# A change to a kernel

A Trainium2 kernel in raw Bass. Each change is traced through the code before it is run; then its result is given, and at the end why.

## The inputs

The reference program's inputs, by name, type and shape:

~~~text
x: float32 [32, 256, 256]
ctx_512: float32 [32, 77, 128]
L0_attn_W_theta: float32 [64, 256]
L0_attn_W_phi: float32 [64, 256]
L0_attn_W_g: float32 [256, 256]
L0_xattn_Wq: float32 [256, 1024]
L0_xattn_Wk: float32 [128, 1024]
L0_xattn_Wv: float32 [128, 1024]
L0_xattn_Wo: float32 [1024, 256]
L0_xattn_bo: float32 [256]
L0_ffn_router_indices: int32 [512, 2]
L0_ffn_routing_weights: float32 [512, 8]
L0_ffn_gate_up_proj: float32 [8, 256, 512]
L0_ffn_gate_up_proj_bias: float32 [8, 512]
L0_ffn_down_proj: float32 [8, 256, 256]
L0_ffn_down_proj_bias: float32 [8, 256]
L1_attn_Wq: float32 [256, 256]
L1_attn_Wk: float32 [256, 256]
L1_attn_Wv: float32 [256, 256]
L1_attn_Wg: float32 [256, 256]
L1_attn_Wgt: float32 [256, 16]
L1_attn_Wo: float32 [256, 256]
L1_xattn_Wq: float32 [256, 256]
L1_xattn_bq: float32 [256]
L1_xattn_Wk: float32 [128, 256]
L1_xattn_bk: float32 [256]
L1_xattn_Wv: float32 [128, 256]
L1_xattn_bv: float32 [256]
L1_ffn_gate_weight: float32 [8, 256]
L1_ffn_ln_gamma: float32 [256]
L1_ffn_ln_beta: float32 [256]
L1_ffn_wi: float32 [8, 256, 1024]
L1_ffn_wo: float32 [8, 1024, 256]
L1_ffn_conf_w1: float32 [128, 256]
L1_ffn_conf_b1: float32 [128]
L1_ffn_conf_w2: float32 [1, 128]
L1_ffn_conf_b2: float32 [1]
L1_ffn_comp_w: float32 [1, 256]
L1_ffn_comp_b: float32 [1]
~~~

## The kernel

This version passes the check below. Parts that the changes do not touch are left out, as marked.

~~~python
from contextlib import ExitStack
import concourse.bass as bass
from concourse import mybir
ALU = mybir.AluOpType
ACT = mybir.ActivationFunctionType
AX = mybir.AxisListType
F32 = mybir.dt.float32
BF16 = mybir.dt.bfloat16
I32 = mybir.dt.int32
P = 128
B, T, D = 32, 256, 256
# ... lines 12 to 20 stand in the diff
        def psum(name, shape):
            return ctx.enter_context(nc.psum_tensor("A_" + name, shape, F32))
        def sem(name):
            return ctx.enter_context(nc.semaphore("A_" + name))
# ... lines 25 to 58 stand in the diff
            def copy_x(p, i, first):
                if not first:
                    pool.wait_ge(uT_done, p - 1)
                for c in range(2):
                    nc.gpsimd.tensor_copy(xn[:, i, c], res[:, p * 2 + c]).then_inc(xn_ready, 1)
            router.numbers(nc).then_inc(numbers, 1)
            for p in range(2):
                pool.wait_ge(x_loaded, 16 * p + 16)
                copy_x(p, p, True)
            with pool.Fori(1, NP // 2) as j:
                for i in range(2):
                    pool.wait_ge(x_loaded, j * 32 + (i + 1) * 16)
# ... lines 71 to 88 stand in the diff
            def transpose_theta(p):
                pe.wait_ge(tp_ready, p + 1)
                for t in range(NT):
# ... lines 92 to 97 stand in the diff
                                                start=t == 0, stop=t == NT - 1)
                last.then_inc(uT_done, 1)
            def transpose_u(p):
                pe.wait_ge(uT_ready, p + 1)
                pe.wait_ge(tT_ready, p + 1)
                for k in range(KD):
                    last = nc.tensor.transpose(ps_ut[:, k * L2:(k + 1) * L2], uT[:, k * P:(k + 1) * P], ident[:])
                last.then_inc(u_done, 1)
            def v_mm(p):
                pe.wait_ge(u_ready, p + 1)
                for k in range(KD):
                    last = nc.tensor.matmul(ps_v[:, 0:D], u[:, k], g_w[:, k], start=k == 0, stop=k == KD - 1)
                last.then_inc(v_done, 1)
            def out_mm(p, i):
                pe.wait_ge(v_ready, p + 1)
                pe.wait_ge(out_added, p)
                for t in range(NT):
                    for c in range(2):
# ... lines 116 to 142 stand in the diff
            v_mm(NP - 1)
# ... lines 144 to 153 stand in the diff
            def copy_uT(p):
                act.wait_ge(uT_done, p + 1)
                nc.scalar.activation(uT[:], ps_uT[:, 0:D], ACT.Copy).then_inc(uT_ready, 1)
            def copy_u(p):
                act.wait_ge(u_done, p + 1)
                nc.scalar.activation(u[:].rearrange("p k l -> p (k l)"), ps_ut[:, 0:KD * L2], ACT.Copy).then_inc(u_ready, 1)
            def copy_v(p):
                act.wait_ge(v_done, p + 1)
# ... lines 162 to 172 stand in the diff
                step(j * 2 + 2, 0)
            copy_theta(NP - 1, 1)
            copy_uT(NP - 1)
            copy_u(NP - 1)
            copy_v(NP - 1)
        @block.vector
        def _(dve):
            def copy_tp(p):
                dve.wait_ge(tp_done, p + 1)
                nc.vector.tensor_copy(tp[:], ps_tp[:]).then_inc(tp_ready, 1)
# ... lines 183 to 196 left out
def cross_attention_weights(nc, ctx, inner):
    shapes = {"wq": [P, KD, inner], "wk": [P, inner], "wv": [P, inner], "wo": [P, inner // P, D], "bo": [P, D]}
    w = {k: ctx.enter_context(nc.sbuf_tensor("B_" + k, shape, F32)) for k, shape in shapes.items()}
    return w, ctx.enter_context(nc.semaphore("B_w_loaded"))
def load_cross_attention_weights(sp, w, w_loaded, i):
    sp.dma_start(w["wq"][:], i["L0_xattn_Wq"].rearrange("(k p) n -> p k n", p=P)).then_inc(w_loaded, 16)
    sp.dma_start(w["wk"][:], i["L0_xattn_Wk"]).then_inc(w_loaded, 16)
    sp.dma_start(w["wv"][:], i["L0_xattn_Wv"]).then_inc(w_loaded, 16)
    sp.dma_start(w["wo"][:], i["L0_xattn_Wo"].rearrange("(k p) n -> p k n", p=P)).then_inc(w_loaded, 16)
    sp.dma_start(w["bo"][:], i["L0_xattn_bo"].rearrange("(a n) -> a n", a=1).partition_broadcast(P)).then_inc(w_loaded, 16)
def cross_attention(nc, res, ident, half, eps, ctxT, ctx_loaded, w, w_loaded):
    H, HD, S = 16, 64, ctxT.shape[2]
    INNER = H * HD
    MT = INNER // P
    Q = 4
    HQ = H // Q
    KB = 3
    G = 32
    U = T // (2 * G)
    GROUPS = [range(0, 3), range(3, 6), range(6, 8)]
    NQ = MT // 2
    with ExitStack() as ctx:
        def sb(name, shape, dt=F32):
            return ctx.enter_context(nc.sbuf_tensor("B_" + name, shape, dt))
        def psum(name, shape):
            return ctx.enter_context(nc.psum_tensor("B_" + name, shape, F32))
        wq, wk, wv, wo, bo = (w[k] for k in ("wq", "wk", "wv", "wo", "bo"))
# ... lines 224 to 227 left out
        xn = sb("xn", [P, NT, D])
        xT = sb("xT", [P, KD, T])
        qT = sb("qT", [P, MT, T])
        ctx_k = sb("ctx_k", [P, 2, S])
        ctx_v = sb("ctx_v", [P, KB * G])
        kT = sb("kT", [P, MT, 2, S])
        v = sb("v", [P, 2, KB, HQ, HD])
        mx = sb("mx", [P, 2, 2 * HQ])
        prob = sb("prob", [P, 2, 2, HQ, KB * G])
        rsum = sb("rsum", [P, U, 2 * HQ])
        rinv = sb("rinv", [P, U, 2 * HQ])
        pT = sb("pT", [P, KB, 2, 2 * U, 2, G])
        oT = sb("oT", [P, MT, T])
        ps_s = [psum(f"ps_s{i}", [P, 2, 512]) for i in range(2)]
        ps_m = psum("ps_m", [P, 4, 512])
        def sem(name):
            return ctx.enter_context(nc.semaphore("B_" + name))
        stats, stats_seen, aggr, var_eps, rstd_ready, xn_ready, resid_ready, ctxk_ready, ctxv_ready, pads_ready, seen = map(
            sem, "stats stats_seen aggr var_eps rstd_ready xn_ready resid_ready ctxk_ready ctxv_ready pads_ready seen".split())
        s_done, av_done, q_done, k_done, v_done, xT_done, w_done = map(
# ... lines 248 to 255 stand in the diff
            def norm_scale(b):
                pool.wait_ge(aggr, b + 1)
                nc.gpsimd.tensor_tensor(veps[:], mv[:, :, 1], eps[:], ALU.add).then_inc(var_eps, 1)
                pool.wait_ge(var_eps, b + 1)
                nc.gpsimd.tensor_tensor(rstd[:], veps[:], half[:], ALU.pow).then_inc(rstd_ready, 1)
            def keep_residual(b):
                pool.wait_ge(xn_ready, b + 1)
# ... lines 263 to 265 left out
            def stage_keys(j, b, first=False):
                if not first:
                    pool.wait_ge(k_done, j * 3)
                    pool.sem_inc(seen)
                nc.gpsimd.tensor_copy(ctx_k[:], ctxT[:, b:b + 2] if first else ctxT[:, bass.ds(b, 2)]).then_inc(ctxk_ready, 1)
            def stage_values(b, first=False):
                if not first:
                    pool.wait_ge(v_done, b * 2)
                    pool.sem_inc(seen)
                nc.gpsimd.tensor_copy(ctx_v[:, 0:S], ctxT[:, b]).then_inc(ctxv_ready, 1)
# ... lines 276 to 280 left out
            nc.gpsimd.memset(prob[:], 0.0).then_inc(pads_ready, 1)
# ... lines 282 to 292 left out
        def _(pe):
            def transpose_x(b, bank):
                pe.wait_ge(xn_ready, b + 1)
                for k in range(KD):
                    for t in range(NT):
                        last = nc.tensor.transpose(ps_m[:, bank, k * T + t * P:k * T + (t + 1) * P],
                                                   xn[:, t, k * P:(k + 1) * P], ident[:])
                last.then_inc(xT_done, 1)
# ... lines 301 to 305 left out
            def project_q(n, bank):
                for i in range(2):
                    m = 2 * n + i
                    for k in range(KD):
                        last = nc.tensor.matmul(ps_m[:, bank, i * T:(i + 1) * T], wq[:, k, m * P:(m + 1) * P], xT[:, k],
                                                start=k == 0, stop=k == KD - 1)
                last.then_inc(q_done, 1)
            def project_v(kb, bank, col, last):
                for q in range(Q):
                    mm = nc.tensor.matmul(ps_m[q * G:(q + 1) * G, bank, col:col + HQ * HD], ctx_v[:, kb * G:(kb + 1) * G],
# ... lines 316 to 330 stand in the diff
                        for q in range(Q):
                            for c in range(2):
                                rows = slice(c * HD, (c + 1) * HD)
                                last = nc.tensor.matmul(ps_s[u % 2][q * G:(q + 1) * G, c, col:col + S],
                                                        qT[rows, r * Q + q, (2 * u + g) * G:(2 * u + g + 1) * G],
                                                        kT[rows, r * Q + q, par], start=True, stop=True)
                last.then_inc(s_done, 1)
            def values(b, par):
                pe.wait_ge(pT_ready, b * U + U)
                pe.wait_ge(v_ready, b * 2 + 2)
                for r in range(2):
                    for kb in range(KB):
                        for q in range(Q):
                            rows = slice(q * G, (q + 1) * G)
                            for c in range(2):
                                last = nc.tensor.matmul(ps_m[c * HD:(c + 1) * HD, q, r * T:(r + 1) * T], v[rows, par, kb, 2 * r + c],
# ... lines 347 to 354 stand in the diff
            def project_values(b, prev):
                pe.wait_ge(ctxv_ready, b + 1)
                if prev:
                    pe.wait_ge(res_ready, b * 2 - 3)
                project_v(0, 0, 0, False)
                project_v(1, 0, HQ * HD, True)
                if prev:
                    pe.wait_ge(res_ready, b * 2 - 2)
                project_v(2, 1, 0, True)
            def project_keys(j):
                pe.wait_ge(ctxk_ready, j + 1)
                project_k(0, 3)
                pe.wait_ge(xT_ready, j * 2 + 1)
# ... lines 368 to 370 left out
            def project_queries(b, keys):
                pe.wait_ge(xT_ready, b + 1)
                for n in range(NQ):
                    if n >= 2:
                        pe.wait_ge(q_ready, b * NQ + (n - 1))
# ... lines 376 to 405 stand in the diff
                project_k(g, g)
            transpose_x(0, 3)
            pe.wait_ge(k_ready, 3)
            pe.wait_ge(xT_ready, 1)
# ... lines 410 to 412 left out
                project_q(n, 2 + n % 2)
            project_values(0, False)
            pe.wait_ge(q_ready, NQ)
# ... lines 416 to 428 stand in the diff
        def _(act):
            def exponential(b, u):
                p = prob[:, u % 2].rearrange("p g h k -> p (g h) k")[:, :, 0:S]
                act.wait_ge(sub_ready, b * U + u + 1)
                nc.scalar.activation(p, p, ACT.Exp, scale=HD ** -0.5).then_inc(exp_ready, 1)
            def copy_k(j, g, bank):
                ms = GROUPS[g]
                act.wait_ge(k_done, j * 3 + (g + 1))
                nc.scalar.activation(kT[:, ms[0]:ms[-1] + 1].rearrange("p m b s -> p (m b s)"), ps_m[:, bank, 0:len(ms) * 2 * S],
                                     ACT.Copy).then_inc(k_ready, 1)
# ... lines 439 to 443 left out
            def copy_x(b, bank):
                act.wait_ge(xT_done, b + 1)
                nc.scalar.activation(xT[:].rearrange("p k t -> p (k t)"), ps_m[:, bank], ACT.Copy).then_inc(xT_ready, 1)
            def copy_v(b, par, bank0, bank1):
                act.wait_ge(v_done, b * 2 + 1)
                nc.scalar.activation(v[:, par, 0:2].rearrange("p a h d -> p (a h d)"), ps_m[:, bank0], ACT.Copy).then_inc(v_ready, 1)
                act.wait_ge(v_done, b * 2 + 2)
                nc.scalar.activation(v[:, par, 2].rearrange("p h d -> p (h d)"), ps_m[:, bank1, 0:HQ * HD], ACT.Copy)\
                    .then_inc(v_ready, 1)
            def copy_oT(b):
                act.wait_ge(av_done, b + 1)
                for r in range(2):
                    nc.scalar.activation(oT[:, 4 * r:4 * r + 4], ps_m[:, :, r * T:(r + 1) * T], ACT.Copy).then_inc(oT_ready, 1)
            def body(b, par, prev=True, keys=None, more=True):
                nb = b + 1
                if prev:
# ... lines 460 to 471 stand in the diff
                    copy_q(nb)
                    copy_v(nb, 1 - par, 0, 1)
                    exponential(nb, 0)
            for g in range(3):
                copy_k(0, g, g)
            copy_x(0, 3)
# ... lines 478 to 489 left out
        def _(dve):
            def norm_stats(b):
                for t in range(NT):
                    last = nc.vector.bn_stats(st[:, t], res[:, b, t])
                last.then_inc(stats, 1)
                dve.wait_ge(stats, b + 1)
                dve.sem_inc(stats_seen)
                for t in range(NT):
                    last = nc.vector.bn_aggr(mv[:, t], st[:, t])
                last.then_inc(aggr, 1)
            def norm_apply(b):
                dve.wait_ge(rstd_ready, b + 1)
                dve.wait_ge(xT_done, b)
                dve.wait_ge(resid_ready, b)
                for t in range(NT):
                    last = nc.vector.tensor_scalar(xn[:, t], res[:, b, t], mv[:, t, 0:1], rstd[:, t:t + 1],
                                                   ALU.subtract, ALU.mult)
                last.then_inc(xn_ready, 1)
            def shift(b, u):
                sc = ps_s[u % 2][:, :, 0:HQ * S].rearrange("p g (h k) -> p g h k", k=S)
                m = mx[:, u % 2].rearrange("p (g h) -> p g h", g=2)
                dve.wait_ge(s_done, b * U + u + 1)
                nc.vector.tensor_reduce(m, sc, AX.X, ALU.max).then_inc(max_ready, 1)
                dve.wait_ge(max_ready, b * U + u + 1)
                nc.vector.tensor_tensor(prob[:, u % 2, :, :, 0:S], sc, m.unsqueeze(3).to_broadcast([P, 2, HQ, S]),
                                        ALU.subtract).then_inc(sub_ready, 1)
            def normalise(b, u, first=False):
                p = prob[:, u % 2].rearrange("p g h k -> p (g h) k")[:, :, 0:S]
                dve.wait_ge(exp_ready, b * U + u + 1)
                nc.vector.tensor_reduce(rsum[:, u], p, AX.X, ALU.add).then_inc(sum_ready, 1)
                dve.wait_ge(sum_ready, b * U + u + 1)
                nc.vector.reciprocal(rinv[:, u], rsum[:, u]).then_inc(inv_ready, 1)
                dve.wait_ge(inv_ready, b * U + u + 1)
                nc.vector.tensor_tensor(p, p, rinv[:, u].unsqueeze(2).to_broadcast([P, 2 * HQ, S]), ALU.mult).then_inc(prob_ready, 1)
                dve.wait_ge(prob_ready, b * U + u + 1)
                if not first:
                    dve.wait_ge(av_done, b)
                for c in range(2):
                    last = nc.vector.transpose(pT[:, :, c, 2 * u:2 * u + 2].rearrange("p a g r j -> p (g r) a j"),
                                               prob[:, u % 2, c].rearrange("p h (a j) -> p h a j", j=G))
                last.then_inc(pT_ready, 1)
# ... lines 531 to 551 stand in the diff
                    shift(nb, 1)
# ... lines 553 to 567 stand in the diff
def expert_ffn(nc, res, ident, half, idx_d, rw_d, wgu_d, bgu_d, wdn_d, bdn_d, prefetch):
    E, NTOK = wgu_d.shape[0], idx_d.shape[0]
    TI = NTOK // P
    NB = NTOK // T
    with ExitStack() as ctx:
        def sb(name, shape, dt=F32):
            return ctx.enter_context(nc.sbuf_tensor("C_" + name, shape, dt))
        def psum(name, shape):
            return ctx.enter_context(nc.psum_tensor("C_" + name, shape, F32))
# ... lines 577 to 592 left out
        xn = sb("xn", [P, TI, D])
        xT = sb("xT", [P, KD, NTOK])
# ... lines 595 to 600 left out
        def sem(name):
            return ctx.enter_context(nc.semaphore("C_" + name))
        in_loaded, gu_loaded0, gu_loaded1, dn_loaded0, dn_loaded1, step, stats, aggr, var_eps, rstd_ready, xn_ready = map(
            sem, "in_loaded gu_loaded0 gu_loaded1 dn_loaded0 dn_loaded1 step stats aggr var_eps rstd_ready xn_ready".split())
        xT_done, xT_ready, coef_ready, cT_done, cT_ready, bias_done, acc_init = map(
            sem, "xT_done xT_ready coef_ready cT_done cT_ready bias_done acc_init".split())
        h_done, h_read, sig_ready, inter_step, inter_ready, d_done, d_read = map(
            sem, "h_done h_read sig_ready inter_step inter_ready d_done d_read".split())
# ... lines 609 to 769 left out
RET_H, RET_D = 16, 16
RET_U = 4
# ... lines 772 to 782 left out
def retention_weights(nc, ctx):
# ... lines 784 to 786 left out
    return w, ctx.enter_context(nc.semaphore("D_w_loaded"))
# ... lines 788 to 792 left out
def gated_retention(nc, res, ident, half, eps, w, w_loaded, prefetch):
    H, HD, U = RET_H, RET_D, RET_U
    HT = H // 2
    with ExitStack() as ctx:
        def sb(name, shape, dt=F32):
            return ctx.enter_context(nc.sbuf_tensor("D_" + name, shape, dt))
        def psum(name, shape):
            return ctx.enter_context(nc.psum_tensor("D_" + name, shape, F32))
        wqk, wvg, wgt, wo, upto, after, head_mask, block_mask, sel, nsel = (w[k] for k in (
# ... lines 802 to 817 left out
        xn = sb("xn", [P, NT, D])
        xT = sb("xT", [P, KD, T])
# ... lines 820 to 845 left out
        oT = sb("oT", [P, 2, T])
# ... lines 847 to 861 left out
        def sem(name):
            return ctx.enter_context(nc.semaphore("D_" + name))
        set_ready, stats, seen, aggr, var_eps, rstd_ready, xn_ready, resid_ready = map(
            sem, "set_ready stats seen aggr var_eps rstd_ready xn_ready resid_ready".split())
        xT_done, qk_done, vg_done, z_done, bc_done, bcT_done, qkT_done, qdT_done = map(
# ... lines 867 to 869 left out
        xT_ready, qk_raw, vg_raw, ssq_ready, ze_ready, zl_ready, dec_ready, qkT_ready, qdT_ready = map(
            sem, "xT_ready qk_raw vg_raw ssq_ready ze_ready zl_ready dec_ready qkT_ready qdT_ready".split())
        exp_ready, oT_ready, osq_ready, o_ready, eg_ready, yT_ready, norm_step = map(
# ... lines 873 to 875 left out
        y_step, y_ready, sg_ready, res_ready = map(sem, "y_step y_ready sg_ready res_ready".split())
# ... lines 877 to 967 left out
        def _(pe):
            def transpose_x(b):
                pe.wait_ge(xn_ready, b + 1)
                for k in range(KD):
                    for t in range(NT):
                        last = nc.tensor.transpose(ps_f[0][:, k * T + t * P:k * T + (t + 1) * P],
                                                   xn[:, t, k * P:(k + 1) * P], ident[:])
                last.then_inc(xT_done, 1)
            def project(b, t, w, bank, done):
                for k in range(KD):
                    last = nc.tensor.matmul(ps_f[bank][:], xT[:, k, t * P:(t + 1) * P], w[:, k], start=k == 0, stop=k == KD - 1)
                last.then_inc(done, 1)
# ... lines 980 to 1021 left out
            def values(b, n):
# ... lines 1023 to 1155 left out
        def _(act):
            def exponential(b, n):
                act.wait_ge(e_done, b * U + n + 1)
                nc.scalar.activation(dexp[:, n % 2], ps_e[:].rearrange("p a n -> p (a n)"), ACT.Exp).then_inc(exp_ready, 1)
            def copy_x(b):
                act.wait_ge(xT_done, b + 1)
                nc.scalar.activation(xT[:].rearrange("p k t -> p (k t)"), ps_f[0][:], ACT.Copy).then_inc(xT_ready, 1)
# ... lines 1163 to 1262 left out
        def _(dve):
            def norm_stats(b):
                for t in range(NT):
                    last = nc.vector.bn_stats(st[:, t], res[:, b, t])
                last.then_inc(stats, 1)
                dve.wait_ge(stats, b + 1)
                dve.sem_inc(seen)
                for t in range(NT):
                    last = nc.vector.bn_aggr(mv[:, t], st[:, t])
                last.then_inc(aggr, 1)
# ... lines 1273 to 1404 left out
    S = w["bv"].shape[0]
    sp.dma_start(w["bv"][:, 0:D], i["L1_xattn_bv"].rearrange("(a n) -> a n", a=1).partition_broadcast(S)).then_inc(w_loaded, 16)
def cross_attention_and_tokens(nc, res, ident, ones, ctxT, w, w_loaded, logits, tok_scale, gate_bias, gammaT, betaT, gateT, x5_d, fin_late, x5_late, out_late, out):
    S = ctxT.shape[2]
# ... lines 1409 to 1411 left out
    with ExitStack() as ctx:
        def sb(name, shape, dt=F32):
            return ctx.enter_context(nc.sbuf_tensor("E_" + name, shape, dt))
        def psum(name, shape):
            return ctx.enter_context(nc.psum_tensor("E_" + name, shape, F32))
# ... lines 1417 to 1437 left out
        xn = sb("xn", [P, NT, D])
        xT = sb("xT", [P, KD, T])
# ... lines 1440 to 1444 left out
        prob = sb("prob", [P, NT, S])
# ... lines 1446 to 1459 left out
        set_ready, bias_ready, stats, seen, aggr, var_eps, rstd_ready, xn_ready, resid_ready, ctx_ready = map(
            sem, "set_ready bias_ready stats seen aggr var_eps rstd_ready xn_ready resid_ready ctx_ready".split())
        xT_done, k_done, kq_done, v_done, s_done, pT_done, o_done = map(
# ... lines 1463 to 1465 left out
        xT_ready, k_ready, kq_ready, v_ready, max_ready, exp_ready, pT_ready, inv_ready, res_ready = map(
# ... lines 1467 to 1521 left out
            def body(b, att, nxt, nxt2, sums, x5):
                if nxt2:
                    stage_context(b + 2)
                if nxt2 or sums:
                    norm_scale(b + 2, 0 if nxt2 else 1, 2 if sums else 1)
                if sums:
                    x5_scales(b - 1, b + 2, first=not x5)
                if nxt2:
                    keep_residual(b + 2)
# ... lines 1531 to 1542 left out
        def _(pe):
            def transpose_x(b):
                pe.wait_ge(xn_ready, b + 1)
                for k in range(KD):
                    for t in range(NT):
                        last = nc.tensor.transpose(ps_x[:, k, t * P:(t + 1) * P], xn[:, t, k * P:(k + 1) * P], ident[:])
                last.then_inc(xT_done, 1)
# ... lines 1550 to 1560 left out
            def project_v(b):
                pe.wait_ge(v_ready, b)
                nc.tensor.matmul(ps_v[0:S, 0:D + E], ctx_cur[:], wv[:], start=True, stop=True).then_inc(v_done, 1)
            def scores(b):
# ... lines 1565 to 1579 left out
            def values(b):
                pe.wait_ge(pT_ready, b + 1)
                pe.wait_ge(v_ready, b + 1)
                pe.wait_ge(res_ready, b * NT)
                for t in range(NT):
                    last = nc.tensor.matmul(ps_o[:, t, 0:D + E], pT[:, t], v[:], start=True, stop=True)
                last.then_inc(o_done, 1)
# ... lines 1587 to 1621 left out
        def _(act):
            def copy_x(b):
                act.wait_ge(xT_done, b + 1)
                nc.scalar.activation(xT[:], ps_x[:], ACT.Copy).then_inc(xT_ready, 1)
# ... lines 1626 to 1633 left out
            def exponential(b):
                act.wait_ge(max_ready, b + 1)
                for t in range(NT):
                    nc.scalar.activation(prob[:, t], s_out[:, t, 0:S], ACT.Exp, bias=nmx[:, t:t + 1],
                                         accum_out=rsum[:, t:t + 1]).then_inc(exp_ready, 1)
# ... lines 1639 to 1668 left out
        def _(dve):
            def norm_stats(first, last_of):
                for i, b in enumerate((first, last_of)):
                    if b is not None:
                        for t in range(NT):
                            last = nc.vector.bn_stats(st[:, i, t], res[:, b, t])
                last.then_inc(stats, 1)
# ... lines 1676 to 1763 left out
        def sb(name, shape, dt=F32):
            return ctx.enter_context(nc.sbuf_tensor("R_" + name, shape, dt))
# ... lines 1766 to 1787 left out
def route(nc, ones, logits, tok_scale, gate_bias, before, table, capacity, xg, router, prefetch):
# ... lines 1789 to 1792 left out
    with ExitStack() as ctx:
        def sb(name, shape, dt=F32):
            return ctx.enter_context(nc.sbuf_tensor("G_" + name, shape, dt))
        def sem(name):
# ... lines 1797 to 1801 left out
        first = sb("first", [P, NTILE])
# ... lines 1803 to 1806 left out
        prob = sb("prob", [P, NTILE])
# ... lines 1808 to 1918 left out
def moe_ffn(nc, ident, half, gammaT, betaT, table, x5_d, xg, wi, wo, w_in, wi_d, wo_d, out, x5_late, out_late, capacity):
    E, _, I = wi_d.shape
    NTOK = x5_d.shape[0]
# ... lines 1922 to 1924 left out
    with ExitStack() as ctx:
        def sb(name, shape, dt=F32):
            return ctx.enter_context(nc.sbuf_tensor("H_" + name, shape, dt))
        def psum(name, shape):
            return ctx.enter_context(nc.psum_tensor("H_" + name, shape, F32))
        def sem(name):
            return ctx.enter_context(nc.semaphore("H_" + name))
# ... lines 1932 to 1946 left out
        stats, seen, aggr, var_eps, rstd_ready, ng_ready, xT_done, tok_ready, h_done, h_ready, d_done, sum_ready, fin_ready = map(
# ... lines 1948 to 1992 left out
            def body(e, u, more, more2):
                if more:
                    norm_scale(e * 2 + 1, EPS)
                norm_scale(e * 2 + 2 if more else E * 2 - 1, EPS / 4)
                keep_slots(e, u)
                if more2:
                    gather(e + 2, u, None)
                scatter(e)
# ... lines 2001 to 2013 left out
            def transpose(e):
                pe.wait_ge(ng_ready, e + 1)
                for k in range(KD):
                    for t in range(TI):
                        last = nc.tensor.transpose(ps_x[k][:, t * P:(t + 1) * P], ng[:, t, k * P:(k + 1) * P], ident[:])
                last.then_inc(xT_done, 1)
# ... lines 2020 to 2037 left out
            def body(e, u, j, first=False, more=True):
                pe.wait_ge(w_in[u], j * 32 + 32)
                pe.wait_ge(tok_ready, e + 1)
                for m in range(MI):
                    hidden(e, u, m, first)
                down(e, u, first, range(TI // 2))
                if more:
                    transpose(e + 1)
                down(e, u, first, range(TI // 2, TI))
# ... lines 2047 to 2061 left out
            def body(e, more):
                for m in range(MI):
                    act.wait_ge(h_done, e * MI + m + 1)
                    nc.scalar.activation(hT[:, m], ps_h[m % 2][:], ACT.Gelu).then_inc(h_ready, 1)
                if more:
                    tokens(e + 1)
# ... lines 2068 to 2118 left out
def program(nc, i, out):
    with ExitStack() as ctx:
        res = ctx.enter_context(nc.sbuf_tensor("res", [P, B, NT, D], F32))
        ident = ctx.enter_context(nc.sbuf_tensor("ident", [P, P], F32))
# ... lines 2123 to 2125 left out
        NTOK, E = B * T, i["L1_ffn_wi"].shape[0]
        router = RouterNumbers(nc, ctx, NTOK // P, E, CAPACITY)
        ctxT = ctx.enter_context(nc.sbuf_tensor("ctxT", [P, B, i["ctxT"].shape[2]], F32))
        set_ready = ctx.enter_context(nc.semaphore("set_ready"))
        ctx_loaded = ctx.enter_context(nc.semaphore("ctx_loaded"))
        with nc.Block() as block:
            @block.gpsimd
            def _(pool):
# ... lines 2134 to 2137 left out
                nc.gpsimd.affine_select(out=ident[:], in_=ones[:], compare_op=ALU.is_equal, fill=0.0, base=0,
                                        pattern=[[-1, P]], channel_multiplier=1)
        with ExitStack() as cross:
            w, w_loaded = cross_attention_weights(nc, cross, i["L0_xattn_Wk"].shape[1])
# ... lines 2142 to 2148 stand in the diff
        gammaT = ctx.enter_context(nc.sbuf_tensor("gammaT", [P, KD], F32))
        betaT = ctx.enter_context(nc.sbuf_tensor("betaT", [P, KD], F32))
        fin_late = ctx.enter_context(nc.sbuf_tensor("fin_late", [P, 4, NT, D], F32))
        x5_late, out_late = (ctx.enter_context(nc.semaphore(name)) for name in ("x5_late", "out_late"))
# ... lines 2153 to 2178 left out
        I = wi_d.shape[2]
        xg = ctx.enter_context(nc.sbuf_tensor("xg", [P, 2, CAPACITY // P, D], F32))
        wi = ctx.enter_context(nc.sbuf_tensor("wi", [P, 2, KD, I], F32))
        wo = ctx.enter_context(nc.sbuf_tensor("wo", [P, 2, I // P, D], F32))
# ... lines 2183 to 2187 left out
        moe_ffn(nc, ident, half, gammaT, betaT, table, x5_d, xg, wi, wo, w_in, wi_d, wo_d, out, x5_late, out_late, CAPACITY)
CAPACITY = 512
def kernel(**inputs):
    import ml_dtypes
    import numpy as np
    import concourse.bacc as bacc
# ... lines 2194 to 2203 stand in the diff
    arrays["L0_ffn_gate_up"] = np.concatenate([w[..., ::2], w[..., 1::2]], -1)
    arrays["L0_ffn_gate_up_bias"] = np.concatenate([bias[:, ::2], bias[:, 1::2]], -1).reshape(len(bias), -1, P).transpose(2, 0, 1)
    for k in ("L1_xattn_bq", "L1_xattn_Wk", "L1_xattn_bk", "L1_xattn_Wv", "L1_xattn_bv", "L1_ffn_ln_gamma", "L1_ffn_ln_beta",
              "L1_ffn_wi", "L1_ffn_wo"):
        arrays[k] = given[k]
    arrays["L1_xattn_WvT"] = given["L1_xattn_Wv"].T
# ... lines 2210 to 2224 left out
    arrays = {k: np.ascontiguousarray(a) for k, a in arrays.items()}
# ... lines 2226 to 2230 left out
~~~

## The check

Each version is built for the chip and then run in the instruction-level simulator with its race detector on. The run must end, and the outputs must be finite and agree with the reference within bounds. A version can fail by a data race, a semaphore race, a deadlock, NaN or inf, wrong values, a read of memory that it has not written, or a refusal by the build. The simulator fills memory that was never written with NaN and refuses most reads of bytes that still belong to an earlier tile.

## Change 1, to the kernel above

~~~diff
--- before.py
+++ after.py
@@ -12,9 +12,10 @@
 NT = T // P
 KD = D // P
 LATENT = 64
-def linear_attention(nc, res, ident, x_in, wthT, wphT, wgT, prefetch, router):
+def linear_attention(nc, res, ident, x_in, xT_in, tp_in, wgT, prefetch, router):
     L2 = 2 * LATENT
     NP = B // 2
+    XB = 4
     with ExitStack() as ctx:
         def sb(name, shape, dt=F32):
             return ctx.enter_context(nc.sbuf_tensor("A_" + name, shape, dt))
@@ -25,34 +26,41 @@
         tp_w = sb("tp_w", [P, KD, L2])
         g_w = sb("g_w", [P, KD, D])
         xn = sb("xn", [P, 2, 2, NT, D])
-        xT = sb("xT", [P, 2, KD, T])
+        xT = sb("xT", [P, XB, 2, KD, T])
         tp = sb("tp", [P, NT, 2, 2, LATENT])
         thetaT = sb("thetaT", [L2, 2, T])
         uT = sb("uT", [L2, D])
         u = sb("u", [P, KD, L2])
         v = sb("v", [L2, D])
-        ps_xT = psum("ps_xT", [P, 2, KD, T])
         ps_tp = psum("ps_tp", [P, NT, 2, 2, LATENT])
         ps_uT = psum("ps_uT", [L2, 512])
         ps_ut = psum("ps_ut", [P, 512])
         ps_v = psum("ps_v", [L2, 512])
         ps_out = psum("ps_out", [P, 2, NT, D])
-        weights, x_loaded, xn_ready, xT_done, xT_ready, tp_done, tp_ready = map(
-            sem, "weights x_loaded xn_ready xT_done xT_ready tp_done tp_ready".split())
+        tp_loaded, g_loaded, x_loaded, xT_loaded0, xT_loaded1, xn_ready, tp_done, tp_ready = map(
+            sem, "tp_loaded g_loaded x_loaded xT_loaded0 xT_loaded1 xn_ready tp_done tp_ready".split())
+        xT_loaded = (xT_loaded0, xT_loaded1)
         tT_done, tT_ready, uT_done, uT_ready, u_done, u_ready, v_done, v_ready, out_done, out_added = map(
             sem, "tT_done tT_ready uT_done uT_ready u_done u_ready v_done v_ready out_done out_added".split())
         numbers = sem("numbers")
         block = ctx.enter_context(nc.Block())
         @block.sync
         def _(sp):
-            sp.dma_start(tp_w[:, :, 0:LATENT], wthT.rearrange("(k p) l -> p k l", p=P)).then_inc(weights, 16)
-            sp.dma_start(tp_w[:, :, LATENT:L2], wphT.rearrange("(k p) l -> p k l", p=P)).then_inc(weights, 16)
-            for c in range(NP):
-                if c:
-                    sp.wait_ge(x_loaded, 16 * c)
-                sp.dma_start(res[:, 2 * c:2 * c + 2], x_in[2 * c:2 * c + 2].rearrange("b (t p) d -> p b t d", p=P)).then_inc(x_loaded, 16)
-                if c == 0:
-                    sp.dma_start(g_w[:], wgT.rearrange("(k p) l -> p k l", p=P)).then_inc(weights, 16)
+            def load_xT(p):
+                sp.dma_start(xT[:, p % XB], xT_in[p]).then_inc(xT_loaded[p % 2], 16)
+            sp.dma_start(tp_w[:], tp_in).then_inc(tp_loaded, 16)
+            load_xT(0)
+            sp.dma_start(res[:, 0:2], x_in[:, 0:2]).then_inc(x_loaded, 16)
+            load_xT(1)
+            sp.dma_start(g_w[:], wgT.rearrange("(k p) l -> p k l", p=P)).then_inc(g_loaded, 16)
+            for p in range(1, NP):
+                sp.wait_ge(x_loaded, 16 * p)
+                sp.dma_start(res[:, 2 * p:2 * p + 2], x_in[:, 2 * p:2 * p + 2]).then_inc(x_loaded, 16)
+                if p + 1 < NP:
+                    sp.wait_ge(xT_loaded[(p + 1) % 2], 16 * ((p + 1) // 2))
+                    if p + 1 >= XB:
+                        sp.wait_ge(tp_done, p + 2 - XB)
+                    load_xT(p + 1)
             prefetch(sp)
         @block.gpsimd
         def _(pool):
@@ -71,18 +79,12 @@
                     copy_x(j * 2 + i, i, False)
         @block.tensor
         def _(pe):
-            def transpose_x(p, i):
-                for c in range(2):
-                    pe.wait_ge(xn_ready, p * 2 + (c + 1))
+            def project(p, slot, c, turn):
+                if c == 0:
+                    pe.wait_ge(xT_loaded[slot % 2], turn)
+                for t in range(NT):
                     for k in range(KD):
-                        for t in range(NT):
-                            last = nc.tensor.transpose(ps_xT[:, c, k, t * P:(t + 1) * P], xn[:, i, c, t, k * P:(k + 1) * P], ident[:])
-                    last.then_inc(xT_done, 1)
-            def project(p, c):
-                pe.wait_ge(xT_ready, p * 2 + (c + 1))
-                for t in range(NT):
-                    for k in range(KD):
-                        last = nc.tensor.matmul(ps_tp[:, t, :, c], xT[:, c, k, t * P:(t + 1) * P],
+                        last = nc.tensor.matmul(ps_tp[:, t, :, c], xT[:, slot, c, k, t * P:(t + 1) * P],
                                                 tp_w[:, k].rearrange("p (s l) -> p s l", s=2), start=k == 0, stop=k == KD - 1)
                 if c == 1:
                     last.then_inc(tp_done, 1)
@@ -92,6 +94,7 @@
                     last = nc.tensor.transpose(ps_ut[:, D + t * P:D + (t + 1) * P], tp[:, t, 0].rearrange("p c l -> p (c l)"), ident[:])
                 last.then_inc(tT_done, 1)
             def uT_mm(p, i):
+                pe.wait_ge(xn_ready, p * 2 + 2)
                 for t in range(NT):
                     for c in range(2):
                         last = nc.tensor.matmul(ps_uT[c * LATENT:(c + 1) * LATENT, 0:D], tp[:, t, 1, c], xn[:, i, c, t],
@@ -116,27 +119,36 @@
                         rows = slice(c * LATENT, (c + 1) * LATENT)
                         last = nc.tensor.matmul(ps_out[:, c, t], thetaT[rows, i, t * P:(t + 1) * P], v[rows], start=True, stop=True)
                 last.then_inc(out_done, 1)
-            def step(p, i, first=False):
-                transpose_x(p + 1, 1 - i)
+            def step(p, slot, turn, first=False):
+                i = slot % 2
                 uT_mm(p, i)
-                if not first:
+                if first:
+                    pe.wait_ge(tp_ready, p + 1)
+                else:
                     out_mm(p - 1, 1 - i)
-                project(p + 1, 0)
+                project(p + 1, (slot + 1) % XB, 0, turn)
                 transpose_u(p)
-                project(p + 1, 1)
+                project(p + 1, (slot + 1) % XB, 1, turn)
+                if first:
+                    pe.wait_ge(g_loaded, 16)
                 v_mm(p)
                 transpose_theta(p + 1)
-            pe.wait_ge(weights, 48)
-            transpose_x(0, 0)
-            project(0, 0)
-            project(0, 1)
+            pe.wait_ge(tp_loaded, 16)
+            project(0, 0, 0, 16)
+            project(0, 0, 1, 16)
             transpose_theta(0)
-            step(0, 0, first=True)
-            step(1, 1)
-            with pe.Fori(1, NP // 2 - 1) as j:
-                step(j * 2, 0)
-                step(j * 2 + 1, 1)
-            step(NP - 2, 0)
+            step(0, 0, 16, first=True)
+            step(1, 1, 32)
+            step(2, 2, 32)
+            step(3, 3, 48)
+            with pe.Fori(1, NP // XB - 1) as j:
+                step(j * 4, 0, j * 32 + 16)
+                step(j * 4 + 1, 1, j * 32 + 32)
+                step(j * 4 + 2, 2, j * 32 + 32)
+                step(j * 4 + 3, 3, j * 32 + 48)
+            step(NP - 4, 0, NP * 8 - 16)
+            step(NP - 3, 1, NP * 8)
+            step(NP - 2, 2, NP * 8)
             uT_mm(NP - 1, 1)
             out_mm(NP - 2, 0)
             transpose_u(NP - 1)
@@ -144,10 +156,6 @@
             out_mm(NP - 1, 1)
         @block.scalar
         def _(act):
-            def copy_x(p):
-                for c in range(2):
-                    act.wait_ge(xT_done, p * 2 + (c + 1))
-                    nc.scalar.activation(xT[:, c], ps_xT[:, c], ACT.Copy).then_inc(xT_ready, 1)
             def copy_theta(p, i):
                 act.wait_ge(tT_done, p + 1)
                 nc.scalar.activation(thetaT[:, i], ps_ut[:, D:D + T], ACT.Copy).then_inc(tT_ready, 1)
@@ -162,11 +170,9 @@
                 nc.scalar.activation(v[:], ps_v[:, 0:D], ACT.Copy, scale=D ** -0.5).then_inc(v_ready, 1)
             def step(p, i):
                 copy_theta(p, i)
-                copy_x(p + 1)
                 copy_uT(p)
                 copy_u(p)
                 copy_v(p)
-            copy_x(0)
             step(0, 0)
             with act.Fori(0, NP // 2 - 1) as j:
                 step(j * 2 + 1, 1)
@@ -248,8 +254,8 @@
             sem, "s_done av_done q_done k_done v_done xT_done w_done".split())
         exp_ready, pT_ready, oT_ready, q_ready, k_ready, v_ready, xT_ready = map(
             sem, "exp_ready pT_ready oT_ready q_ready k_ready v_ready xT_ready".split())
-        max_ready, sub_ready, sum_ready, inv_ready, prob_ready, res_ready, pe_seen = map(
-            sem, "max_ready sub_ready sum_ready inv_ready prob_ready res_ready pe_seen".split())
+        max_ready, sub_ready, sum_ready, inv_ready, prob_ready, res_ready = map(
+            sem, "max_ready sub_ready sum_ready inv_ready prob_ready res_ready".split())
         block = ctx.enter_context(nc.Block())
         @block.gpsimd
         def _(pool):
@@ -316,15 +322,7 @@
                                           wv[:].rearrange("p (r q n) -> p q r n", r=2, q=Q)[:, q], start=True, stop=True)
                 if last:
                     mm.then_inc(v_done, 1)
-            def project_values(b, bank0, bank1, free0, free1):
-                pe.wait_ge(ctxv_ready, b + 1)
-                free0()
-                project_v(0, bank0, 0, False)
-                project_v(1, bank0, HQ * HD, True)
-                free1()
-                project_v(2, bank1, 0, True)
             def scores(u, par):
-                pe.sem_inc(pe_seen)
                 for g in range(2):
                     for r in range(2):
                         col = (2 * g + r) * S
@@ -347,8 +345,9 @@
                                                         pT[rows, kb, c, :, r], start=kb == 0, stop=kb == KB - 1)
                 last.then_inc(av_done, 1)
             def project_out(b, t, bank):
-                pe.wait_ge(oT_ready, b * 2 + 2)
                 for m in range(MT):
+                    if t == 0 and m % (MT // 2) == 0:
+                        pe.wait_ge(oT_ready, b * 2 + 1 + m // (MT // 2))
                     last = nc.tensor.matmul(ps_m[:, bank, 0:D], oT[:, m, t * P:(t + 1) * P], wo[:, m],
                                             start=m == 0, stop=m == MT - 1)
                 last.then_inc(w_done, 1)
@@ -376,30 +375,33 @@
                     elif keys is not None:
                         pe.wait_ge(k_ready, keys * 3 + 2 + n)
                     project_q(n, 2 + n % 2)
-            def body(b, par, prev=True, keys=None, more=True):
-                nb = b + 1
+            def body(b):
+                nb, prev, more = b + 1, b > 0, b + 1 < B
+                keys = nb // 2 if more and nb % 2 == 0 else None
                 pe.wait_ge(sub_ready, b * U + 1)
-                scores(2, par)
+                scores(2, b % 2)
                 pe.wait_ge(sub_ready, b * U + 2)
-                scores(3, par)
+                scores(3, b % 2)
                 if prev:
                     project_out(b - 1, 0, 0)
+                if more:
+                    transpose_x(nb, 2)
+                if prev:
                     project_out(b - 1, 1, 1)
                 if more:
-                    transpose_x(nb, 2)
                     if keys is not None:
                         project_keys(keys)
                     project_queries(nb, keys)
                     project_values(nb, prev)
                     pe.wait_ge(sub_ready, b * U + 3)
                     pe.wait_ge(q_ready, nb * NQ + NQ)
-                    scores(0, 1 - par)
+                    scores(0, nb % 2)
                     pe.wait_ge(sub_ready, b * U + 4)
-                    scores(1, 1 - par)
+                    scores(1, nb % 2)
                     pe.wait_ge(v_ready, nb * 2 + 2)
                 else:
                     pe.wait_ge(res_ready, b * 2)
-                values(b, par)
+                values(b, b % 2)
             pe.wait_ge(w_loaded, 80)
             pe.wait_ge(ctxk_ready, 1)
             for g in range(3):
@@ -416,13 +418,8 @@
             scores(0, 0)
             scores(1, 0)
             pe.wait_ge(v_ready, 2)
-            body(0, 0, prev=False)
-            body(1, 1, keys=1)
-            with pe.Fori(1, B // 2 - 1) as j:
-                body(j * 2, 0)
-                body(j * 2 + 1, 1, keys=j + 1)
-            body(B - 2, 0)
-            body(B - 1, 1, more=False)
+            for b in range(B):
+                body(b)
             project_out(B - 1, 0, 0)
             project_out(B - 1, 1, 1)
         @block.scalar
@@ -460,12 +457,11 @@
                     copy_oT(b - 1)
                 exponential(b, 1)
                 exponential(b, 2)
+                exponential(b, 3)
                 if more:
                     copy_x(nb, 2)
                 if keys is not None:
                     copy_k(keys, 0, 3)
-                exponential(b, 3)
-                if keys is not None:
                     copy_k(keys, 1, 2)
                     copy_k(keys, 2, 3)
                 if more:
@@ -531,21 +527,21 @@
             def add_out(b, t):
                 dve.wait_ge(w_done, b * 2 + t + 1)
                 nc.vector.tensor_tensor(res[:, b, t], res[:, b, t], ps_m[:, t, 0:D], ALU.add).then_inc(res_ready, 1)
-            def body(b, first=False, more=True):
+            def body(b, first=False, more=True, stats=True):
                 nb = b + 1
-                if more:
-                    norm_stats(nb)
-                normalise(b, 0, first)
-                normalise(b, 1, first)
                 if more:
                     norm_apply(nb)
                 shift(b, 2)
                 shift(b, 3)
+                normalise(b, 0, first)
+                normalise(b, 1, first)
                 normalise(b, 2, first)
                 if not first:
                     dve.wait_ge(resid_ready, b)
                     add_out(b - 1, 0)
                     add_out(b - 1, 1)
+                if stats:
+                    norm_stats(nb + 1)
                 normalise(b, 3, first)
                 if more:
                     shift(nb, 0)
@@ -553,15 +549,14 @@
             dve.wait_ge(pads_ready, 2)
             norm_stats(0)
             norm_apply(0)
+            norm_stats(1)
             shift(0, 0)
             shift(0, 1)
             body(0, first=True)
-            body(1)
-            with dve.Fori(1, B // 2 - 1) as j:
-                body(j * 2)
-                body(j * 2 + 1)
-            body(B - 2)
-            body(B - 1, more=False)
+            with dve.Fori(1, B - 2) as b:
+                body(b)
+            body(B - 2, stats=False)
+            body(B - 1, more=False, stats=False)
             dve.wait_ge(resid_ready, B)
             for t in range(NT):
                 add_out(B - 1, t)
@@ -2142,7 +2137,7 @@
             def prefetch_cross(sp):
                 sp.dma_start(ctxT[:], i["ctxT"].rearrange("b p s -> p b s")).then_inc(ctx_loaded, 16)
                 load_cross_attention_weights(sp, w, w_loaded, i)
-            linear_attention(nc, res, ident, i["x"], i["L0_attn_W_thetaT"], i["L0_attn_W_phiT"], i["L0_attn_W_gT"], prefetch_cross, router)
+            linear_attention(nc, res, ident, i["x"], i["xT"], i["L0_attn_tp"], i["L0_attn_W_gT"], prefetch_cross, router)
             cross_attention(nc, res, ident, half, eps, ctxT, ctx_loaded, w, w_loaded)
         before = ctx.enter_context(nc.sbuf_tensor("before", [P, P], F32))
         gateT = ctx.enter_context(nc.sbuf_tensor("gateT", [P, KD, E], F32))
@@ -2194,10 +2189,13 @@
     from concourse.bass_utils import run_bass_kernel_spmd
     nc = bacc.Bacc("TRN2", target_bir_lowering=False, num_devices=1)
     given = {k: np.asarray(v) for k, v in inputs.items()}
-    arrays = {k: given[k] for k in ("x", "L0_xattn_Wq", "L0_xattn_Wk", "L0_xattn_Wv", "L0_xattn_Wo", "L0_xattn_bo")}
+    arrays = {k: given[k] for k in ("L0_xattn_Wq", "L0_xattn_Wk", "L0_xattn_Wv", "L0_xattn_Wo", "L0_xattn_bo")}
     arrays["ctxT"] = given["ctx_512"].transpose(0, 2, 1)
-    for k in ("L0_attn_W_theta", "L0_attn_W_phi", "L0_attn_W_g"):
-        arrays[k + "T"] = given[k].T
+    arrays["x"] = given["x"].reshape(B, NT, P, D).transpose(2, 0, 1, 3)
+    arrays["xT"] = given["x"].reshape(B // 2, 2, T, KD, P).transpose(0, 4, 1, 3, 2)
+    tp = np.concatenate([given["L0_attn_W_theta"], given["L0_attn_W_phi"]], 0)
+    arrays["L0_attn_tp"] = tp.T.reshape(KD, P, 2 * LATENT).transpose(1, 0, 2)
+    arrays["L0_attn_W_gT"] = given["L0_attn_W_g"].T
     for k in ("L0_ffn_router_indices", "L0_ffn_routing_weights", "L0_ffn_down_proj", "L0_ffn_down_proj_bias"):
         arrays[k] = given[k]
     w, bias = given["L0_ffn_gate_up_proj"], given["L0_ffn_gate_up_proj_bias"]
~~~

### Trace

1. Hunks, in order.
   - `linear_attention`: takes `xT_in`, `tp_in`; `xT` becomes `[P, 4, 2, KD, T]`; `ps_xT`, `xT_done` and `xT_ready` go; new `tp_loaded`, `g_loaded`, `xT_loaded0/1`.
   - SP: `load_xT` with slots p % 4 and parity semaphores.
   - PE: `transpose_x` removed, `project` gets slot and turn, `uT_mm` waits `xn_ready`, `step` unrolled by 4.
   - ACT: `copy_x` removed.
   - Cross attention: `pe_seen` removed, `project_out` splits its `oT_ready` wait, PE `body` is static and moves `transpose_x`.
   - ACT `body`: `exponential(b, 3)` moves earlier.
   - DVE `body`: `shift(b, 2)`, `shift(b, 3)` move ahead of `normalise(b, 0)`, `normalise(b, 1)`; `norm_stats` moves one batch ahead.
   - Host: new arrays for `x`, `xT`, `L0_attn_tp`.

2. Do the `turn` values match the loads? Pair q needs 16*(q//2+1) on `xT_loaded[q % 2]`. step(0) projects q=1 with 16, step(1) q=2 with 32, step(2) q=3 with 32, step(3) q=4 with 48. With NP=16 the Fori runs j=1,2. At j=2, step(8) projects q=9 with 80 and step(11) q=12 with 112. The tail gives q=13: 112, q=14: 128, q=15: 128. All match.

3. Can two loads fill one semaphore together? load 2 waits `xT_loaded[0]` 16, load 3 waits `xT_loaded[1]` 16, load 4 waits 32, load 15 waits 112 on parity 1 (loads 1 to 13 make seven). Each parity has one load in flight. Slot reuse: load 4 waits `tp_done` 1, posted by the last matmul of `project(0)`; load 15 waits 12, which is pair 11, the last user of slot 3. Closed.

4. Who now covers the waits that left with `transpose_x`? `uT_mm(p)` waits `xn_ready` 2p+2 before reading `xn[:, i]`. `ps_tp` is rewritten by `project(p+1)` after `transpose_theta(p)` waited `tp_ready` p+1. `g_w` is covered by `g_loaded` before the first `v_mm`, and `tp_w` by `tp_loaded`. In bank `ps_ut`, `transpose_u(p)` waits `tT_ready` p+1 and `transpose_theta(p+1)` follows the `u_ready` wait in `v_mm(p)`, so ACT and PE stay apart there.

5. Host layouts. `x` becomes [P, B, NT, D], equal to `res`. `xT` is [16, P, 2, KD, T], so `xT_in[p]` equals one slot. `tp.T` is [256, 128], reshaped and transposed to [P, KD, 128], theta in the first 64 columns as before. `xT` grows from 4 to 16 KiB per partition; `res` is 64 KiB and the other printed A tensors and weights are far under the limit.

6. `project_out(b, 0, 0)`: it now starts after `oT_ready` 2b+1, one of the two copies in `copy_oT(b)`. Does the second copy still use what PE writes? `copy_oT` reads `ps_m[:, :, r * T:(r + 1) * T]`. For r=1 that is columns 256:512 of all four banks, bank 0 included. PE matmuls m=0..3 write `ps_m[:, 0, 0:D]`, columns 0:256 of bank 0. The bytes are disjoint, but the bank and all quadrants are the same. The Trainium skill's PSUM page says a TensorE write and a ScalarE read on one bank × quadrant at once raise an error, even at disjoint columns.

7. Is there another ordering between them? For the last batch PE runs `values(31)`, then `project_out(31, 0, 0)` waits `oT_ready` 63. ACT posts 63 on finishing r=0 and starts r=1 directly, about 1024 columns per partition. PE starts writing bank 0 at the same point; the wait for 64 comes only at m=4. Nothing separates m=0..3 from the r=1 read. Inside the loop, scores(2) and scores(3) come before it, but they wait only on `sub_ready`, which does not include the copy. This is an unordered bank conflict.

8. `transpose_x(nb, 2)` in its new place: `project_out(b-1, 0, 0)` has by then passed the full 2b at m=4, so both copies have left bank 2. Closed.

9. DVE reorder. `shift(b, u)` writes `prob[:, u % 2, :, :, 0:S]`, and `prob` keeps two slots (`[P, 2, 2, HQ, KB * G]`, unchanged). New order at b=0: `norm_apply(1)`, `shift(0, 2)` writing slot 0, `shift(0, 3)` writing slot 1, then `normalise(0, 0)` reading slot 0. Batch 0's u=0 probabilities were put in slot 0 by `shift(0, 0)` and `exponential(0, 0)`. Is slot 0 consumed before `shift(0, 2)`? Its only consumer is `normalise(0, 0)`, which is now later.

10. Does anything hold `shift(b, 3)` until the ACT work on slot 1 ends? `shift` waits `s_done` and its own `max_ready`. `s_done` for u=3 comes from PE after `sub_ready` b*4+2, which is the subtraction of `shift(b, 1)` and not the exponential. ACT runs `exponential(b, 1)` in place on slot 1 in its own `body`, after `copy_oT(b-1)` where there is one. Before the change `normalise(b, 1)` waited `exp_ready` b*4+2 ahead of `shift(b, 3)`; that wait now stands behind it. In a middle batch b=5: `shift(5, 3)` needs `s_done` 24, `exponential(5, 1)` needs `sub_ready` 22, and neither waits for the other. DVE writes and ACT reads and writes the same SBUF bytes unordered.

11. Even where ACT happens to be early, the data is lost: `normalise(b, 0)` sums and transposes slot 0 after scores of u=2 replaced the exponentials of u=0. ACT's `exponential(b, 2)` also waits only `sub_ready` b*4+3, so it can work in place on slot 0 while `normalise(b, 0)` reduces and scales it, since `exp_ready` b*4+1 is already satisfied. That is a second unordered pair on the same bytes.

12. `norm_stats(nb + 1)` one batch ahead: it follows `norm_apply(nb)` on DVE, and its `stats` wait covers that call before `bn_aggr` runs, so `mv` and `rstd` of nb have been used. Aggregates cover batches 0,1, then b+2 for b=0..29, all 32. Parts of the pool loop are left out, so its order is not judged. `pe_seen` has no printed waiter.

13. Weighing: the `prob` overlap is met first, already in batch 0 or 1, with no ordering between DVE and ACT; the bank 0 conflict follows. Wrong values would come later, behind the race reports. No cyclic wait appears in the printed lines. The forecast is a data race.

Verdict before the run: it fails with a data race (chance of passing: 3 in 100).

### Result

The version failed with a data race.

~~~text
RaceCondition: Single-core race (core 0)
WRITE(B_prob) without proper synchronization with prior op WRITE(B_prob) which is Activation instruction #75, but this WRITE is only synchronized with Activation instructions through #74.
Prior Instruction I-8795 : ACT Activation wait:S[B_sub_ready]>=1 out=[dt.float32@B_prob_set:[[1536, 128], [96, 8], [1, 77]]] in=[dt.float32@B_prob_set:[[1536, 128], [96, 8], [1, 77]], 0, 0.125, 0] func=ActivationFunctionType.Exp  update:S[B_exp_ready]++1
Current Instruction I-9043 : DVE TensorTensor wait:S[B_max_ready]>=3 out=[dt.float32@B_prob_set:[[1536, 128], [96, 8], [1, 77]]] in=[dt.float32@B_ps_s0_set:[[1024, 128], [512, 2], [1, 308]], dt.float32@B_mx_set:[[16, 128], [1, 8], [0, 77]]] op=AluOpType.subtract  update:S[B_sub_ready]++1
  Fi
~~~

## Trying a fix

Step 9 found it: `shift(0, 2)` (`B_max_ready`>=3) overwrites slot 0, where `exponential(0, 0)` (`B_sub_ready`>=1, Activation #75) may still write; the ordering reaches only #74. `prob` needs `U` slots; the message is cut. The bank conflict of steps 6 and 7 needs its full wait back.

~~~diff
--- before.py
+++ after.py
@@ -240,5 +240,5 @@
         v = sb("v", [P, 2, KB, HQ, HD])
         mx = sb("mx", [P, 2, 2 * HQ])
-        prob = sb("prob", [P, 2, 2, HQ, KB * G])
+        prob = sb("prob", [P, U, 2, HQ, KB * G])
         rsum = sb("rsum", [P, U, 2 * HQ])
         rinv = sb("rinv", [P, U, 2 * HQ])
@@ -346,7 +346,6 @@
                 last.then_inc(av_done, 1)
             def project_out(b, t, bank):
+                pe.wait_ge(oT_ready, b * 2 + 2)
                 for m in range(MT):
-                    if t == 0 and m % (MT // 2) == 0:
-                        pe.wait_ge(oT_ready, b * 2 + 1 + m // (MT // 2))
                     last = nc.tensor.matmul(ps_m[:, bank, 0:D], oT[:, m, t * P:(t + 1) * P], wo[:, m],
                                             start=m == 0, stop=m == MT - 1)
@@ -426,5 +425,5 @@
         def _(act):
             def exponential(b, u):
-                p = prob[:, u % 2].rearrange("p g h k -> p (g h) k")[:, :, 0:S]
+                p = prob[:, u].rearrange("p g h k -> p (g h) k")[:, :, 0:S]
                 act.wait_ge(sub_ready, b * U + u + 1)
                 nc.scalar.activation(p, p, ACT.Exp, scale=HD ** -0.5).then_inc(exp_ready, 1)
@@ -508,8 +507,8 @@
                 nc.vector.tensor_reduce(m, sc, AX.X, ALU.max).then_inc(max_ready, 1)
                 dve.wait_ge(max_ready, b * U + u + 1)
-                nc.vector.tensor_tensor(prob[:, u % 2, :, :, 0:S], sc, m.unsqueeze(3).to_broadcast([P, 2, HQ, S]),
+                nc.vector.tensor_tensor(prob[:, u, :, :, 0:S], sc, m.unsqueeze(3).to_broadcast([P, 2, HQ, S]),
                                         ALU.subtract).then_inc(sub_ready, 1)
             def normalise(b, u, first=False):
-                p = prob[:, u % 2].rearrange("p g h k -> p (g h) k")[:, :, 0:S]
+                p = prob[:, u].rearrange("p g h k -> p (g h) k")[:, :, 0:S]
                 dve.wait_ge(exp_ready, b * U + u + 1)
                 nc.vector.tensor_reduce(rsum[:, u], p, AX.X, ALU.add).then_inc(sum_ready, 1)
@@ -523,5 +522,5 @@
                 for c in range(2):
                     last = nc.vector.transpose(pT[:, :, c, 2 * u:2 * u + 2].rearrange("p a g r j -> p (g r) a j"),
-                                               prob[:, u % 2, c].rearrange("p h (a j) -> p h a j", j=G))
+                                               prob[:, u, c].rearrange("p h (a j) -> p h a j", j=G))
                 last.then_inc(pT_ready, 1)
             def add_out(b, t):
~~~

Each `u` now owns a slot, next written by `shift(b + 1, u)`, after `normalise(b, u)` has waited for the exponential; the new order of `shift` and `normalise` stays. `prob` grows from 6 to 12 KiB per partition, and the memset of `prob[:]` covers all four slots. The full `oT_ready` wait closes no new cycle, since the split version already waited for the same count at m=4 and the matmuls m=0..3 post nothing. The left-out pool loop, facing statistics one batch ahead, is the main remaining risk. Chance of passing: 85 in 100.

The patched version passed the check.

The run confirms that four `prob` slots end the race, with the moved `shift` calls kept. That cures the fault; the patched version was not run on a chip. The restored `oT_ready` wait gives up part of the change, the overlap of the first half of `project_out` with the second copy of `copy_oT`. No run tested that hunk alone, so neither the bank conflict nor its mending is proven by the result.

## Why change 1 failed

The deciding rule, from the message, is that a write must be synchronized with another engine's prior write of the same bytes. Before the change, `normalise(b, 0)` stood ahead of both shifts on DVE, and its `exp_ready` wait ordered the exponential before slot 0 was overwritten. The remaining route, `s_done` from PE, rests for this slot on `sub_ready`.

A chip would be harmed too: the Trainium skill's architecture page calls unsynced concurrent access to the same memory a real hazard.

The trace in hindsight. The forecast of a data race was right. Steps 9 to 11 decided it, and they hold. Step 10 worked out the slot 1 twin, u=1 against u=3, while the message names u=0 against u=2, with the same cause.

Steps 6 and 7 named a second fault, a PE write against an ACT read in bank 0, which no message confirms. The patched version lacks it, because `project_out` again waits for both copies before its first matmul. Step 12 left the Pool order open because lines are left out; the patched version passed with `norm_stats` one batch ahead, so that part of the change needed no repair for the check.

To carry over. When a producer is moved ahead of an earlier consumer on one engine, count how many results are now live against the buffer's slots, and check whether the wait that guarded reuse by another engine was carried by the consumer that moved behind.
